# A change to a kernel

A Trainium2 kernel in raw Bass. Each change is traced through the code before it is run; then its result is given, and at the end why.

## The inputs

From the reference program:

~~~python
kernel_name = 'mk_gnn_preln_d4_gnn_r16_606a63'
~~~

The reference program's inputs, by name, type and shape:

~~~text
x: float32 [3125, 64]
src: int32 [100000]
dst: int32 [100000]
edge_type_8: int32 [100000]
edge_weight: float32 [100000]
edge_weight_n2: float32 [100000]
L0_gnn_W: float32 [64, 64]
L0_gnn_b: float32 [64]
L0_gnn_deg_coeff: float32 [2]
L0_gnn_coeff_param: float32 [3]
L0_gnn_scale_param: float32 [1]
L1_gnn_W_self: float32 [64, 64]
L1_gnn_b_self: float32 [64]
L1_gnn_W: float32 [8, 64, 64]
L1_gnn_att_src: float32 [8, 64]
L1_gnn_att_dst: float32 [8, 64]
L1_gnn_bias: float32 [8, 64]
L2_gnn_We1: float32 [128, 128]
L2_gnn_be1: float32 [128]
L2_gnn_We2: float32 [128, 1]
L2_gnn_be2: float32 [1]
L2_gnn_Wn1: float32 [192, 128]
L2_gnn_bn1: float32 [128]
L2_gnn_Wn2: float32 [128, 64]
L2_gnn_bn2: float32 [64]
L3_gnn_W_l: float32 [64, 256]
L3_gnn_b_l: float32 [256]
L3_gnn_W_r: float32 [64, 256]
L3_gnn_b_r: float32 [256]
L3_gnn_att: float32 [4, 64]
L3_gnn_bias_gat: float32 [64]
L3_gnn_gamma1: float32 [64]
L3_gnn_beta1: float32 [64]
L3_gnn_W1: float32 [64, 256]
L3_gnn_b1: float32 [256]
L3_gnn_W2: float32 [256, 64]
L3_gnn_b2: float32 [64]
L3_gnn_gamma2: float32 [64]
L3_gnn_beta2: float32 [64]
~~~

## The kernel

This version passes the check below. Parts that the changes do not touch are left out, as marked.

~~~python
from contextlib import ExitStack
import concourse.bass as bass
from concourse import mybir
ALU = mybir.AluOpType
ACT = mybir.ActivationFunctionType
AX = mybir.AxisListType
F32 = mybir.dt.float32
I32 = mybir.dt.int32
BF16 = mybir.dt.bfloat16
P = 128
N = 3125
NT = 25
NP = P * NT
# ... lines 14 to 16 left out
T = 784
EP = P * T
EL = E - (P - 1) * T
NG = T // K
LOOPS = NG // 2
D = 64
R = 8
H = 4
HD = H * D
HID = 128
FF = 256
NB = 5
NBATCH = NT // NB
# ... lines 30 to 50 left out
STEPS3 = 7
READS3 = 3
# ... lines 53 to 56 left out
        self.engine, self.count = engine, {}
    def done(self, instruction, semaphore):
        self.count[semaphore.name] = self.count.get(semaphore.name, 0) + 1
        instruction.then_inc(semaphore, 1)
        self.engine.wait_ge(semaphore, self.count[semaphore.name])
class Beats:
    def __init__(self, engine, semaphore, each):
        self.engine, self.semaphore, self.each, self.g, self.k = engine, semaphore, each, 0, each
    def group(self, g):
        assert self.k == self.each, (self.semaphore.name, self.k)
        self.g, self.k = g, 0
    def add(self, instruction):
        instruction.then_inc(self.semaphore, 1)
        self.k += 1
    def wait(self, back=0):
        value = self.g * self.each + (self.k - back)
        if not isinstance(value, int) or value > 0:
            self.engine.wait_ge(self.semaphore, value)
    def done(self, instruction):
        self.add(instruction)
        self.wait()
# ... lines 78 to 83 left out
def quads(engine, body, apart=0):
# ... lines 85 to 101 left out
def gnn_program(nc, x, src, dst, etype, adj_v, deg_v, w0, b0, deg_coeff, coeff_param, scale_param,
# ... lines 103 to 105 left out
    with ExitStack() as ctx:
        def sb(name, shape, dt=F32):
            return ctx.enter_context(nc.sbuf_tensor(name, shape, dt))
        def sem(name):
            return ctx.enter_context(nc.semaphore(name))
# ... lines 111 to 118 left out
        spill1, spill3 = dram("spill1", [EP, D]), dram("spill3", [EP, HD])
        state1, state2, state3 = (
            dram(f"state{n}", [EP + 1 + P, width]) for n, width in ((1, D), (2, 2 * D), (3, D)))
        betas = dram("betas", [EP + 1, 2 * R])
# ... lines 123 to 137 left out
        zidx, eidx = sb("zidx", [P, NT], I32), sb("eidx", [P, NT], I32)
# ... lines 139 to 142 left out
        xn, hn, agg = (sb(n, [P, NT, D]) for n in ("xn", "hn", "agg"))
        lnv = sb("lnv", [P, 4, NT])
        per_dst, limit, rnv = sb("per_dst", [P, TILES]), sb("limit", [P, TILES]), sb("rnv", [P, 2, TILES])
        hst = sb("hst", [P, NB, D])
        hT_full = sb("hT", [P, NB, P])
# ... lines 148 to 159 left out
        sc = sb("sc", [P, 16])
        w0_sb, wself_full, wrel_full = sb("w0_sb", [D, 2, D]), sb("wself_sb", [P, D]), sb("wrel_sb", [P, R, D])
        we1_full, wlr_full, wa_full = sb("we1_sb", [P, 2, HID]), sb("wlr_sb", [P, 2, HD]), sb("wa", [P, 2, R])
# ... lines 163 to 172 left out
        psum = ctx.enter_context(nc.psum_tensor("psum", [P, 8, 512], F32))
# ... lines 174 to 188 left out
        def bank(b, n=1):
            return psum[:, b:b + n, :].rearrange("p a b -> p (a b)")
# ... lines 191 to 194 left out
        row, row_at, row_loads, at = {}, {}, [], 0
# ... lines 196 to 231 left out
        g1, ds = quad(25200, D), area(12600, T, 2 * R)
# ... lines 233 to 247 left out
        beta_n = area(10600, NT, 2 * R)
        prod1 = area(2000, NB * R, D).rearrange("p (j r) c -> p j r c", r=R)
        red1 = area(4700, NB, D)
        tb2 = area(0, NB, W2)
        bn_rows = area(1000, NT, HID)
        g2, z2, hold2 = quad(0, W2), quad(6200, HID), area(10300, HID)
        pr2, e2, m2, st2 = area(10500, K, HID), area(11600, 4, K), pair(11700, D), pair(12800, 2 * D)
        agg2 = area(0, NT, 2 * D)
# ... lines 256 to 258 left out
        g3, z3, hold3 = quad(0, W3), quad(8400, W3), area(16800, W3)
# ... lines 260 to 270 left out
        tab_out = sem("tab_out")
        rows_out = sem("rows_out")
        put_out = sem("put_out")
# ... lines 274 to 288 stand in the diff
        plus_in, plus_out = sem("plus_in"), sem("plus_out")
        hot, counted, tallied, indices = (sem(n) for n in ("hot", "counted", "tallied", "indices"))
        to_spread, spread_up = sem("to_spread"), sem("spread_up")
        root_in, root_out = sem("root_in"), sem("root_out")
        staged, turned, lifted, mixed, taken = (sem(n) for n in ("staged", "turned", "lifted", "mixed", "taken"))
        mixed_a, taken_a = sem("mixed_a"), sem("taken_a")
# ... lines 295 to 301 stand in the diff
            sem(n) for n in ("blocks_set", "columns_up", "spread0", "alike_set", "gained", "taken0", "apart"))
        squared, norms_up, piece_up, piece_set, turned0, due_set = (
# ... lines 304 to 309 left out
        filled3, summed3, work3, scored = (sem(n) for n in ("filled3", "summed3", "work3", "scored"))
# ... lines 311 to 317 left out
        def need(engine, semaphore, value):
            if not isinstance(value, int) or value > 0:
                engine.wait_ge(semaphore, value)
# ... lines 321 to 327 stand in the diff
            return not isinstance(j, int) or j >= n
        def before_of(g, s, uses, back=1):
# ... lines 330 to 332 left out
        def batches(engine, body):
            body(0)
            with engine.Fori(1, NBATCH) as b:
                body(b)
        def parts(s):
            return ((0, 3, mixed_a, taken_a, {1: 0, 2: 5, 5: 10}[s]), (3, NB, mixed, taken, 5 * s))
        def batches_ahead(engine, prepare, body, early=False, finish=None):
# ... lines 340 to 354 left out
        def group_rows(table, g, groups=1):
            return table[0:EP, :].rearrange(by_edge, t=T)[:, bass.ds(g * K, groups * K), :]
# ... lines 357 to 374 left out
        def _(sp):
# ... lines 376 to 425 left out
            def table1(b):
                sp.wait_ge(taken, 5 + b + 1)
                sp.sem_inc(turns, 1)
                sp.dma_start(tab1.rearrange("(p i r) c -> p i r c", i=NT, r=R)[:, bass.ds(b * NB, NB), :, :], tb1).then_inc(tab_out, 16)
            batches(sp, table1)
            sp.wait_ge(taken, 2 * NBATCH)
# ... lines 432 to 434 left out
            sp.wait_ge(put_out, 16 * 1 * NT)
# ... lines 436 to 442 stand in the diff
                    ring_load("1a", g, s, (got[s], uses[0] * 16 * K))
                if late(g, 3):
                    spill1a(g - 3, (s - 3) % 4, before_of(g, s, uses, 3)[0])
            quads(sp, load1a)
            for g in range(NG - 3, NG):
                spill1a(g, g % 4, g // 4)
            def table2(b):
                sp.wait_ge(taken, 15 + b + 1)
# ... lines 451 to 456 stand in the diff
            def load_group(n, put_rows, rows, filled_to, summed, g, s, uses):
                again = not isinstance(g, int) or g >= 4
                ring_load(n, g, s, *(((got[s], (uses[0] + past(n, s)) * 16 * K),) if again else ()))
                if again:
                    sp.wait_ge(filled_to, (g - 3) * K + 1)
# ... lines 462 to 468 stand in the diff
                sp.sem_inc(turns, 1)
                sp.dma_start(tab3.rearrange(by_node, i=NT)[:, bass.ds(b * NB, NB), :], tb3[:, bass.ds(b * NB, NB), :]).then_inc(tab_out, 16)
# ... lines 471 to 474 left out
            sp.wait_ge(tab_out, 16 * (1 + 3 * NBATCH))
            quads(sp, lambda g, s, uses: load_group("3a", put3, z3, filled3, summed3, g, s, uses))
            def load3c(g, s, uses):
                if not isinstance(g, int) or g >= 4:
                    sp.wait_ge(made3, (g - 3) * KD)
# ... lines 480 to 486 stand in the diff
            for lo, hi in ((0, SPREAD), (SPREAD, NV)):
                sp.dma_start(out.rearrange(by_node, i=NT)[lo:hi, :, :], xn[lo:hi, :, :]).then_inc(result_out, 16)
            sp.wait_ge(result_out, 32)
        @block.gpsimd
        def _(pool):
            tally = Tally(pool)
# ... lines 493 to 508 left out
            tally.done(pool.iota(node_trash[:, :], pattern=[[1, NT]], base=EP, channel_multiplier=NT,
                                 allow_small_or_imprecise_dtypes=True), consts)
            for full in (hT_full, wrel_full, we1_full, wlr_full, wa_full, wla_full):
# ... lines 512 to 517 stand in the diff
                pool.sem_inc(turns, 1)
            def put(n, table, rows, batch=None):
                for i in range(NT) if batch is None else range(batch * NB, batch * NB + NB):
                    pool.indirect_dma_start(out=table[:, :], out_offset=bass.IndirectOffsetOnAxis(ap=zidx[:, i:i + 1], axis=0),
                                            in_=rows[:, i, :], in_offset=None).then_inc(put_out, 16)
            def hold(n, table, rows, index=dst0[:, 0:1]):
                pool.indirect_dma_start(out=rows, out_offset=None, in_=table[:, :],
                                        in_offset=bass.IndirectOffsetOnAxis(ap=index, axis=0)).then_inc(hold_in, 16)
            def gather(n, table, rows, word, h):
                for k in range(K):
                    pool.indirect_dma_start(out=rows[:, h, k, :], out_offset=None, in_=table[:, :],
                                            in_offset=bass.IndirectOffsetOnAxis(ap=ring[:, h, word + k:word + k + 1], axis=0)
                                            ).then_inc(got[h], 16)
            def whole_segments(n, table, use, rows):
                last = bass.IndirectOffsetOnAxis(ap=open_end[:, :], axis=0)
                ready(*((states_out[s], 16 * states_before(n, s)) for s in range(4)))
                pool.indirect_dma_start(out=rows, out_offset=None, in_=table[:, :], in_offset=last).then_inc(open_moved, 16)
# ... lines 535 to 540 stand in the diff
                        ready((agg_in, 16 * (before + i)))
                    pool.indirect_dma_start(out=rows[:, i, :], out_offset=None, in_=table[:, :],
                                            in_offset=bass.IndirectOffsetOnAxis(ap=index[:, i:i + 1], axis=0)).then_inc(agg_in, 16)
            def add0(w):
                ready((apart, w * 2 + 3))
                for u in range(GW):
# ... lines 547 to 549 left out
                    for k in range(K):
                        pool.indirect_dma_start(out=weights0[:, :], out_offset=bass.IndirectOffsetOnAxis(ap=words0[:, g, k:k + 1], axis=0),
                                                in_=words0f[:, g, K + k:K + k + 1], in_offset=None).then_inc(added[u], 16)
# ... lines 553 to 566 left out
                put(1, put1, dn1, b)
            ready((rows_out, 16 * 1))
# ... lines 569 to 584 stand in the diff
            def gather2(g, s, uses):
                ready((ring_in[s], (uses[0] + past("2", s)) * 16 + 16),
                      *(((summed2, g - 3), (made2, g - 3)) if not isinstance(g, int) or g >= 4 else ()))
# ... lines 588 to 594 stand in the diff
            ready((rows_out, 16 * 3), (tab_out, 16 * (1 + 3 * NBATCH)), (put_out, 16 * 3 * NT))
# ... lines 596 to 602 stand in the diff
            def messages3(g, s, uses):
                ready((loaded[s], uses[0] * 16 + 16 * (1 + after(3, s))), *(((heads3, g - 1),) if late(g, 2) else ()))
# ... lines 605 to 614 left out
        def _(act):
# ... lines 616 to 645 left out
            with nc.allow_non_contiguous_dma(reason="bias columns"):
                act.dma_start(colb[:, 0:1], bn1.unsqueeze(1)).then_inc(params_in, 16)
                act.dma_start(colb[:, 1:3], b_f1.rearrange("(a p) -> p a", a=2)).then_inc(params_in, 16)
                for half in range(2):
                    act.dma_start(colb[half * D:(half + 1) * D, 3:4], b0.unsqueeze(1)).then_inc(params_in, 16)
# ... lines 651 to 656 stand in the diff
                    need(act, mixed, 5 * s + b)
                else:
                    act.wait_ge(hidden, read)
                act.activation(hT[:, :, :], bank(6, 2)[0:D, 0:BC].rearrange("d (j n) -> d j n", n=P), ACT.Copy).then_inc(lifted, 1)
            def lift_only(s):
                batches(act, lambda b: lift(s, b))
            deviation(0)
            lift_only(0)
            act.wait_ge(taken, NBATCH)
            act.dma_start(tab0.rearrange(by_node, i=NT), wh).then_inc(tab_out, 16)
            act.wait_ge(norms_up, 1)
            act.activation(per_src, bank(0, 7)[:, 0:NP], ACT.Sqrt).then_inc(norm_out, 1)
# ... lines 669 to 688 left out
            act.activation(ds[:, :, 0:R], f1.rearrange("p r t -> p t r"), ACT.Copy).then_inc(soft_exp, 1)
            act.wait_ge(soft_exp, 3)
# ... lines 691 to 697 stand in the diff
            def messages1(g, s, use, again):
                act.wait_ge(loaded[s], use * 16 + 16)
                if again:
                    act.wait_ge(filled1, (g - 3) * K + 1)
                    act.wait_ge(states_out[s], use * 16)
# ... lines 703 to 705 left out
            def keep1c(g, s):
                act.wait_ge(filled1, g * K + K)
                act.dma_start(group_rows(state1, g), y1[:, s, :, :]).then_inc(states_out[s], 16)
# ... lines 709 to 722 left out
            def keep_states(use, work, run, table, rows, g, s, uses):
# ... lines 724 to 727 left out
                act.dma_start(group_rows(table, g, 2), rows[:, s:s + 2, :, :].rearrange("p a k d -> p (a k) d")).then_inc(states_out[s], 16)
            def pass_sums(use, work, run, reset, table, rows):
                def marks_and_states(g, s, uses):
# ... lines 731 to 735 left out
                    act.activation(reset[:, s:s + 2, :, 1:K], over(marks.unsqueeze(2), P, 2, D, K - 1), ACT.Copy).then_inc(resets, 1)
                    if late(g, 2):
                        keep_states(use, work, run, table, rows, g - 2, (s - 2) % 4, before_of(g, s, uses, 2))
                act.wait_ge(weights_set, use + 1)
# ... lines 740 to 747 stand in the diff
            def gate(g, s, uses):
                h = s % 2
# ... lines 750 to 752 left out
                act.activation(e2[:, 2 + h, :], e2[:, h, :], ACT.Sigmoid, bias=par[:, 6:7]).then_inc(gate2, 1)
# ... lines 754 to 760 left out
            def lift2(b):
                lift(4, b, read=b)
                act.wait_ge(turned_m, b + 1)
                act.activation(mT2, bank(4, 2)[:, 0:BC], ACT.Copy).then_inc(lifted_m, 1)
                act.wait_ge(hidden, b + 1)
# ... lines 766 to 784 stand in the diff
                act.wait_ge(mixed, 30 + b)
                for c in range(2):
# ... lines 787 to 793 stand in the diff
            pe.wait_ge(consts, 8)
            for n, rows in ((0, keyt), (1, baset)):
# ... lines 796 to 830 left out
            def products(s, body, finish=None):
                batches_ahead(pe, lambda b: turn(s, b), body, finish=finish)
            def mix(s, b, main, narrow=None, cut=True):
                pe.wait_ge(lifted, 5 * s + b + 1)
                def product(j, at, rhs):
                    width = rhs.shape[1]
                    return pe.matmul(bank(0, 6)[:, at + j * width:at + (j + 1) * width], lhsT=hT_full[:, j, :], rhs=rhs, start=True, stop=True)
                for lo, hi, done, used, base in parts(s) if cut else ((0, NB, mixed, taken, 5 * s),):
                    need(pe, used, base + b)
                    if narrow is not None and lo == 0:
                        for j in range(NB):
                            product(j, 5 * 512, narrow)
                    for j in range(lo, hi):
                        mm = product(j, 0, main)
                    mm.then_inc(done, 1)
            def spread(column, b, at):
                return pe.matmul(bank(b)[:, at:at + P], lhsT=over(column, P, P), rhs=ident[:, :], start=True, stop=True)
# ... lines 848 to 903 left out
            def dots0(at, c):
# ... lines 905 to 907 left out
                for half in range(2):
                    side, lo = slice(half * D, half * D + D), (2 * c + half) * NP // 8
# ... lines 910 to 920 left out
            for half in range(2):
# ... lines 922 to 924 left out
                    mm = pe.matmul(bank(0, 4)[side, i * D:(i + 1) * D], lhsT=by_place[:, i, :], rhs=ident[side, side], start=True, stop=True)
# ... lines 926 to 934 stand in the diff
            def spread1_of(u, h):
                if late(u, 2):
# ... lines 937 to 959 left out
            carry(3, heads[:, :], R)
# ... lines 961 to 967 stand in the diff
                pe.wait_ge(filled, g * steps + K)
                if not isinstance(g, int) or g >= 2:
# ... lines 970 to 1049 left out
        def _(dve):
            tally = Tally(dve)
            def step(instruction):
                tally.done(instruction, vec)
            def spread(ap, *shape):
                return ap.to_broadcast(list(shape))
# ... lines 1056 to 1177 left out
            def norm_relu(n):
                col = [lnv[:, k, :] for k in range(4)]
                step(dve.tensor_reduce(col[0], xn[:, :, :], AX.X, ALU.add))
                step(dve.scalar_tensor_tensor(out=hn[:, :, :], in0=spread(col[0].unsqueeze(2), P, NT, D), scalar=-1.0 / D, in1=xn[:, :, :],
                                              op0=ALU.mult, op1=ALU.add))
                step(dve.tensor_tensor(agg[:, :, :], hn[:, :, :], hn[:, :, :], ALU.mult))
                step(dve.tensor_reduce(col[1], agg[:, :, :], AX.X, ALU.add))
                dve.sem_inc(root_in, 1)
                dve.wait_ge(root_out, n + 1)
# ... lines 1187 to 1192 stand in the diff
            def node_phase(s, rows, body):
                batches_ahead(dve, lambda b: stage(s, b, rows), body, early=True)
            def product(first, n, width):
                return bank(0, 6)[:, first:first + n].rearrange("p (j c) -> p j c", c=width)
# ... lines 1197 to 1200 left out
            def nodes0(b):
                dve.wait_ge(mixed, b + 1)
# ... lines 1203 to 1254 left out
            def fill(beats, rows, first, g, s, k):
# ... lines 1256 to 1258 left out
                before = rows[:, s, k - 1, :] if k else first if isinstance(g, int) and g == 0 else rows[:, (s - 1) % 4, K - 1, :]
# ... lines 1260 to 1285 left out
            for rows, folded in ((wlr_sb[:, :, :], wla), (sides_b, att_b)):
                n = rows.shape[0]
                prod = area(22800, 2, HD)[0:n, :, :]
# ... lines 1289 to 1294 stand in the diff
                    dve.wait_ge(cells_in[place], at // 3 * 16 + 16)
                dve.scalar_tensor_tensor(out=cells[:, place, columns], in0=per_src[:, columns], scalar=limit[:, ORDER[at]:ORDER[at] + 1],
# ... lines 1297 to 1303 left out
            def similarity0(at, c):
                weights = cells[:, at % 3, c * NP // 4:(c + 1) * NP // 4].rearrange("p (b n) -> p b n", b=2)
# ... lines 1306 to 1393 left out
            def over_partitions(use, source, width, op):
# ... lines 1395 to 1402 left out
                rows, flag = bank(0)[0:width, 0:P], flag[0:width, :]
# ... lines 1404 to 1461 left out
            def sum_in(beats, run, values, g, s):
                beats.group(g)
                beats.wait()
                before = zero[:, 0:D] if isinstance(g, int) and g == 0 else run[:, (s - 1) % 4, :, K - 1]
                beats.add(dve.scalar_tensor_tensor(out=values[:, :, 0], in0=before, scalar=mark(ns, g, 0), in1=values[:, :, 0],
                                                   op0=ALU.mult, op1=ALU.add))
            def sum_up(use, beats, run, reset, values, g, s, uses):
# ... lines 1469 to 1471 left out
                beats.wait()
# ... lines 1473 to 1481 left out
            dve.wait_ge(filled1, NG * K)
            over_partitions(4, y1, D, "sum")
# ... lines 1484 to 1496 stand in the diff
                    n = hi - lo
# ... lines 1498 to 1526 stand in the diff
            def relu2(g, h):
                beats2.group(g)
                beats2.wait()
# ... lines 1530 to 1532 left out
            def reduce2(g, h):
                beats2.wait()
                need(dve, gate2, g - 1 if not isinstance(g, int) else max(g - 1, 0))
                beats2.add(dve.tensor_reduce(e2[:, h, :], pr2, AX.X, ALU.add))
            def sum2(g, s, uses, k):
                h = s % 2
                if k == 0:
                    scans2.group(g)
                    dve.wait_ge(made2, g + 1)
                    if late(g, 2):
                        before = (s - 2) % 4
                        dve.wait_ge(states_out[before], (before_of(g, s, uses, 2)[0] + (1 + states_before(1, before))) * 16)
                start = isinstance(g, int) and g == 0 and k == 0
                prior = st2[:, h, k - 1, :] if k else st2[:, 1 - h, K - 1, :]
                scans2.wait(1 if k else 0)
# ... lines 1548 to 1550 left out
                scans2.wait(1)
                scans2.add(dve.scalar_tensor_tensor(out=st2[:, h, k, D:2 * D], in0=lowest[:, :] if start else prior[:, D:2 * D],
# ... lines 1553 to 1559 stand in the diff
                        relu2(g - 2, s % 2)
                    if late(g, 2) and k == 3:
# ... lines 1562 to 1578 left out
            dve.sem_inc(c_scan, 1)
            dve.wait_ge(c_back, 6)
            step(dve.tensor_copy(cin[:, :], bank(1)[:, 0:2 * D]))
            dve.sem_inc(c_in, 1)
# ... lines 1583 to 1585 left out
            dve.sem_inc(ended, 1)
            step(dve.tensor_tensor(xn[:, :, :], xn[:, :, :], hn[:, :, :], ALU.add))
# ... lines 1588 to 1594 stand in the diff
                beats2n.group(b)
                dve.wait_ge(mixed, 20 + b + 1)
                red = area(9000, NB, D)
                beats2n.done(dve.tensor_tensor(red, bank(2)[:, 0:NB * D].rearrange("p (j c) -> p j c", c=D),
                                               spread(row["bn2"].unsqueeze(1), P, NB, D), ALU.add))
# ... lines 1600 to 1606 stand in the diff
                at = bass.ds(b * NB, NB)
                for lo, hi, done, used, base in parts(5):
# ... lines 1609 to 1624 left out
            def relu3(g, h, part):
                if part == 0:
                    beats3.group(g)
                    dve.wait_ge(summed3, g + 1)
# ... lines 1629 to 1632 left out
            def reduce3(part):
                columns = slice(part * K // 4, (part + 1) * K // 4)
                beats3.wait(part)
                beats3.add(dve.tensor_reduce(rs3[:, columns, :], pr3[:, columns, :].rearrange("p k (h c) -> p k h c", c=D), AX.X, ALU.add))
            def linear3(g, s):
                beats3.add(dve.tensor_tensor(zl3, g3[:, s, :, HD:W3], z3[:, s, :, HD:W3], ALU.add))
            def score3(g):
# ... lines 1640 to 1646 stand in the diff
                        score3(g - 3)
                    if late(g, 2):
# ... lines 1649 to 1656 left out
            for g in (NG - 2, NG - 1):
# ... lines 1658 to 1660 left out
                for part in range(4):
                    reduce3(part)
# ... lines 1663 to 1669 stand in the diff
                dve.sem_inc(soft_in, 1)
            segment_totals(8, score, f3, H, "sum", ns[:, :], lambda: nl[:, :], spare3, lambda: first_last[:, :], ready=lambda r: dve.wait_ge(soft_exp, 3 + r + 1))
# ... lines 1672 to 1674 left out
            dve.sem_inc(ended, 1)
            step(dve.memset(reset3[:, :, :, 0:1], 0.0))
            makes3, sums3 = Beats(dve, made3, KD), Beats(dve, work3c, 2)
            dve.sem_inc(weights_set, 1)
# ... lines 1679 to 1699 left out
            dve.wait_ge(work3c, NG * 2)
            over_partitions(10, run3, D, "sum")
            dve.wait_ge(open_moved, 80)
            step(dve.tensor_tensor(open_sum[:, 0:D], open_sum[:, 0:D], cin[:, 0:D], ALU.add))
# ... lines 1704 to 1710 stand in the diff
                def over_nodes(rows, use):
                    step(dve.tensor_reduce(col[0], rows.rearrange("p i c -> p c i"), AX.X, ALU.add))
                    dve.sem_inc(to_spread, 1)
                    dve.wait_ge(spread_up, 3 + use + 1)
                over_nodes(agg[:, :, :], 2 * n)
                step(dve.tensor_scalar(col[1], bank(0)[:, 0:D], 1.0 / N, None, ALU.mult))
                step(dve.tensor_tensor(agg[:, :, :], agg[:, :, :], spread(col[1].unsqueeze(1), P, NT, D), ALU.subtract))
                step(dve.tensor_tensor(cg, agg[:, :, :], agg[:, :, :], ALU.mult))
# ... lines 1719 to 1725 stand in the diff
                if beta:
                    step(dve.tensor_tensor(agg[:, :, :], agg[:, :, :], spread(row[beta].unsqueeze(1), P, NT, D), ALU.add))
            batch_norm(0, "gamma1", "beta1")
            beats3n = Beats(dve, node_vec[6], 1)
            def nodes3b(b):
                beats3n.group(b)
                dve.wait_ge(mixed, 30 + b + 1)
                beats3n.done(dve.tensor_tensor(red3, bank(4)[:, 0:NB * D].rearrange("p (j c) -> p j c", c=D),
                                               spread(row["b_f2"].unsqueeze(1), P, NB, D), ALU.add))
                dve.tensor_tensor(agg[:, bass.ds(b * NB, NB), :], agg[:, bass.ds(b * NB, NB), :], red3, ALU.add).then_inc(taken, 1)
            node_phase(6, agg, nodes3b)
            dve.wait_ge(taken, 7 * NBATCH)
# ... lines 1738 to 1758 left out
~~~

## The check

Each version is built for the chip and then run in the instruction-level simulator with its race detector on. The run must end, and the outputs must be finite and agree with the reference within bounds. A version can fail by a data race, a semaphore race, a deadlock, NaN or inf, wrong values, a read of memory that it has not written, or a refusal by the build. The simulator fills memory that was never written with NaN and refuses most reads of bytes that still belong to an earlier tile.

## Change 1, to the kernel above

~~~diff
--- before.py
+++ after.py
@@ -274,15 +274,16 @@
         hold_in = sem("hold_in")
         ring_in = [sem(f"ring_in{s}") for s in range(4)]
         loaded = [sem(f"loaded{s}") for s in range(4)]
-        rows_in = {n: [sem(f"rows_in{n}_{h}") for h in range(w)] for n, w in (("2", 4), ("3a", 4))}
         got = [sem(f"got{s}") for s in range(4)]
-        kept = {n: [sem(f"kept{n}_{h}") for h in range(w)] for n, w in (("1a", 4), ("3a", 4))}
+        kept = [sem(f"kept{s}") for s in range(4)]
         states_out = [sem(f"states_out{s}") for s in range(4)]
         added = [sem(f"added{u}") for u in range(GW)]
         cells_in = [sem(f"cells_in{s}") for s in range(3)]
         ds_in, beta_out = sem("ds_in"), sem("beta_out")
         open_moved = sem("open_moved")
         agg_in = sem("agg_in")
+        loops_in, arrived = ([sem(f"{name}{b}") for b in range(NBATCH)] for name in ("loops_in", "arrived"))
+        rows_up = sem("rows_up")
         result_out = sem("result_out")
         padded, zeroed, consts = sem("padded"), sem("zeroed"), sem("consts")
         vec, turns = sem("vec"), sem("turns")
@@ -295,7 +296,7 @@
         staged_m, hidden, hidden_up, lifted_m, turned_m = sem("staged_m"), sem("hidden"), sem("hidden_up"), sem("lifted_m"), sem("turned_m")
         flags_read = sem("flags_read")
         BACKWARD = (1, 3, 7, 9)
-        node_vec = {n: sem(f"node_vec{n}") for n in range(1, 7)}
+        node_vec = {n: sem(f"node_vec{n}") for n in (1, 2, 3, 4, 6)}
         norm_in, norm_out = sem("norm_in"), sem("norm_out")
         wa_set = sem("wa_set")
         blocks_set, columns_up, spread0, alike_set, gained, taken0, apart = (
@@ -321,7 +322,7 @@
         def groups_at(s):
             return (NG - s + 3) // 4
         def after(n, s):
-            return groups_at(s) if n == 3 else 0
+            return {1: 0, "2": 1, "3a": 2, 3: 3}[n] * groups_at(s)
         def past(n, s):
             return {"1a": 0, "2": 1, "3a": 2}[n] * groups_at(s)
         def late(j, n):
@@ -436,7 +437,7 @@
             sp.dma_start(ds, put1[0:EP, :].rearrange(by_edge, t=T)).then_inc(ds_in, 16)
             def spill1a(g, s, use):
                 sp.wait_ge(got[s], use * 16 * K + 16 * K)
-                sp.dma_start(group_rows(spill1, g), g1[:, s, :, :]).then_inc(kept["1a"][s], 16)
+                sp.dma_start(group_rows(spill1, g), g1[:, s, :, :]).then_inc(kept[s], 16)
                 clear_columns(sp, put3, g * K, K, 2, zero3_out)
             def load1a(g, s, uses):
                 if late(g, 4):
@@ -451,6 +452,7 @@
                 sp.sem_inc(turns, 1)
                 sp.dma_start(tab2.rearrange(by_node, i=NT)[:, bass.ds(b * NB, NB), :], tb2).then_inc(tab_out, 16)
             batches(sp, table2)
+            sp.wait_ge(rows_up, NBATCH)
             sp.dma_start(rows2.rearrange(by_node, i=NT), bn_rows).then_inc(rows_out, 16)
             sp.wait_ge(put_out, 16 * 2 * NT)
             sp.wait_ge(rows_out, 16 * 2)
@@ -462,7 +464,7 @@
                     sp.wait_ge(summed, g - 3)
                     if n == "3a":
                         sp.wait_ge(work3, (g - 4) * STEPS3 + READS3)
-                sp.dma_start(rows[:, s, :, :], group_rows(put_rows, g)).then_inc(rows_in[n][s], 16)
+                sp.dma_start(rows[:, s, :, :], group_rows(put_rows, g)).then_inc(loaded[s], 16)
             quads(sp, lambda g, s, uses: load_group("2", put2, z2, filled2, summed2, g, s, uses))
             def table3(b):
                 sp.wait_ge(taken, 25 + b + 1)
@@ -480,7 +482,7 @@
                     sp.wait_ge(made3b, g - 3)
                 sp.dma_start(gc3[:, s, :, :], group_rows(spill3, g)).then_inc(loaded[s], 16)
             for s in range(4):
-                sp.wait_ge(kept["3a"][s], 16 * groups_at(s))
+                sp.wait_ge(kept[s], 16 * 2 * groups_at(s))
             sp.wait_ge(scored, NG)
             quads(sp, load3c)
             sp.wait_ge(result_set, 1)
@@ -512,6 +514,7 @@
                 tally.done(pool.memset(full[D:P, :, :], 0.0), consts)
             for full in (wself_full, wn1h_full, wf1_full):
                 tally.done(pool.memset(full[D:P, :], 0.0), consts)
+            tally.done(pool.memset(hT_full[D:D + 1, :, :], 1.0), consts)
             def ready(*waits):
                 for semaphore, value in waits:
                     need(pool, semaphore, value)
@@ -535,6 +538,10 @@
                 ready((ended, use))
                 pool.indirect_dma_start(out=table[:, :], out_offset=last, in_=rows, in_offset=None).then_inc(open_moved, 16)
                 ready((open_moved, 32 * n))
+            def collect_batches(table, index, rows, landed):
+                for i in range(NT):
+                    pool.indirect_dma_start(out=rows[:, i, :], out_offset=None, in_=table[:, :],
+                                            in_offset=bass.IndirectOffsetOnAxis(ap=index[:, i:i + 1], axis=0)).then_inc(landed[i // NB], 16)
             def collect(n, table, index, rows, before=None):
                 for i in range(NT):
                     if before is not None and i and i % NB == 0:
@@ -569,16 +576,15 @@
             hold(1, rows1, dinit1)
             ready((tab_out, 16 * (1 + 1 * NBATCH)))
             def gather1(g, s, uses):
-                ready((ring_in[s], uses[0] * 16 + 16), *(((kept["1a"][s], uses[0] * 16),) if late(g, 4) else ()))
+                ready((ring_in[s], uses[0] * 16 + 16), *(((kept[s], uses[0] * 16),) if late(g, 4) else ()))
                 gather("1a", tab1, g1, M_REL, s)
             quads(pool, gather1)
             whole_segments(1, state1, 1, open_sum[:, 0:D])
             ready((beta_out, 16))
-            collect(1, betas, eidx, beta_n, before=0)
-            ready((agg_in, 16 * NT))
-            collect(1, state1, eidx, agg)
+            collect_batches(betas, eidx, beta_n, loops_in)
+            collect_batches(state1, eidx, agg, arrived)
             for b in range(NBATCH):
-                ready((taken, 15 + b + 1))
+                ready((rows_up, b + 1))
                 put(2, put2, bn_rows, b)
             ready((rows_out, 16 * 2), (tab_out, 16 * (1 + 2 * NBATCH)), (put_out, 16 * 2 * NT))
             hold(2, rows2, hold2)
@@ -588,7 +594,7 @@
                 gather("2", tab2, g2, M_SRC, s)
             quads(pool, gather2)
             whole_segments(2, state2, 2, open_sum[:, 0:2 * D])
-            collect(2, state2, eidx, agg2, before=2 * NT)
+            collect(2, state2, eidx, agg2, before=0)
             for b in range(NBATCH):
                 ready((taken, 25 + b + 1), *(((zero3_out, 16 * NG),) if b == 0 else ()))
                 put(3, put3, xr_rows, b)
@@ -596,7 +602,7 @@
             hold(3, rows3, hold3)
             def gather3(g, s, uses):
                 ready((ring_in[s], (uses[0] + past("3a", s)) * 16 + 16),
-                      *(((summed3, g - 3), (work3, (g - 4) * STEPS3 + READS3), (kept["3a"][s], uses[0] * 16)) if not isinstance(g, int) or g >= 4 else ()))
+                      *(((summed3, g - 3), (work3, (g - 4) * STEPS3 + READS3), (kept[s], (uses[0] + groups_at(s)) * 16)) if not isinstance(g, int) or g >= 4 else ()))
                 gather("3a", tab3, g3, M_SRC, s)
             quads(pool, gather3)
             pool.wait_ge(weights_set, 2)
@@ -651,6 +657,10 @@
             def deviation(n):
                 act.wait_ge(root_in, n + 1)
                 act.activation(lnv[:, 2, :], lnv[:, 1, :], ACT.Sqrt, bias=sc[:, 13:14], scale=1.0 / D).then_inc(root_out, 1)
+            def deviation_of(use, b):
+                act.wait_ge(root_in, use + 1)
+                at = bass.ds(b * NB, NB)
+                act.activation(lnv[:, 2, at], lnv[:, 1, at], ACT.Sqrt, bias=sc[:, 13:14], scale=1.0 / D).then_inc(root_out, 1)
             def lift(s, b, read=None):
                 act.wait_ge(turned, 5 * s + b + 1)
                 if read is None or isinstance(b, int) and b == 0:
@@ -691,7 +701,7 @@
             act.dma_start(betas[0:EP, :].rearrange(by_edge, t=T), ds).then_inc(beta_out, 16)
             act.wait_ge(weights_set, 1)
             def load1c(g, s, uses):
-                act.wait_ge(kept["1a"][s], uses[0] * 16 + 16)
+                act.wait_ge(kept[s], uses[0] * 16 + 16)
                 if late(g, 4):
                     act.wait_ge(made1, g - 3)
                 act.dma_start(gc1[:, s, :, :], group_rows(spill1, g)).then_inc(loaded[s], 16)
@@ -740,8 +750,16 @@
                 quads(act, marks_and_states)
                 keep_states(use, work, run, table, rows, NG - 2, (NG - 2) % 4, ((NG - 2) // 4, (NG - 2) // 2))
             lift_only(2)
-            deviation(2)
-            lift_only(3)
+            def ends2(b):
+                act.wait_ge(mixed, 15 + b + 1)
+                halves = bank(0, 6)[:, 0:NB * 2 * HID].rearrange("p (j c) -> p j c", c=2 * HID)
+                act.activation(bn_rows[:, bass.ds(b * NB, NB), :], halves[:, :, HID:2 * HID], ACT.Copy).then_inc(rows_up, 1)
+            for b in range(NBATCH):
+                deviation_of(2 + b, b)
+                if b:
+                    ends2(b - 1)
+                lift(3, b)
+            ends2(NBATCH - 1)
             def keep2(g, s):
                 act.wait_ge(scan2, g * 2 * K + 2 * K)
                 act.dma_start(group_rows(state2, g), st2[:, s % 2, :, :]).then_inc(states_out[s], 16)
@@ -766,19 +784,19 @@
                 act.wait_ge(mixed, 20 + b)
                 act.activation(hidT2, bank(0, 2)[:, 0:BC], ACT.Relu, bias=colb[:, 0:1]).then_inc(hidden_up, 1)
             batches(act, lift2)
-            deviation(3)
+            deviation(7)
             lift_only(5)
             def keep3a(g, s, uses):
                 act.wait_ge(got[s], (uses[0] + past("3a", s)) * 16 * K + 16 * K)
-                act.dma_start(group_rows(spill3, g), g3[:, s, :, 0:HD]).then_inc(kept["3a"][s], 16)
+                act.dma_start(group_rows(spill3, g), g3[:, s, :, 0:HD]).then_inc(kept[s], 16)
             quads(act, keep3a)
             for s in range(4):
-                act.wait_ge(kept["3a"][s], 16 * ((NG - s + 3) // 4))
+                act.wait_ge(kept[s], 16 * 2 * groups_at(s))
             for r in range(H):
                 act.wait_ge(soft_in, 3 + r + 1)
                 act.activation(score[:, r, :], score[:, r, :], ACT.Exp).then_inc(soft_exp, 1)
             pass_sums(1, work3c, run3, reset3, state3, st3)
-            act.wait_ge(root_in, 5)
+            act.wait_ge(root_in, 9)
             act.activation(bnv[:, 3, :], bnv[:, 2, :], ACT.Sqrt).then_inc(root_out, 1)
             def lift3(b):
                 lift(6, b, read=NBATCH + 2 * b)
@@ -787,7 +805,7 @@
                     act.wait_ge(hidden, NBATCH + 2 * b + c + 1)
                     act.activation(hid3[:, c, :], bank(2 * c, 2)[:, 0:BC], ACT.Relu, bias=colb[:, 1 + c:2 + c]).then_inc(hidden_up, 1)
             batches(act, lift3)
-            act.wait_ge(root_in, 6)
+            act.wait_ge(root_in, 10)
             act.activation(bnv[:, 3, :], bnv[:, 2, :], ACT.Sqrt).then_inc(root_out, 1)
         @block.tensor
         def _(pe):
@@ -926,9 +944,9 @@
                 mm.then_inc(turned0, 1)
                 pe.wait_ge(turned0, half + 4)
             pe.wait_ge(sums_taken, 1)
-            pe.wait_ge(wa_set, 4)
+            pe.wait_ge(wa_set, 6)
             wrel_all = wrel_full[:, :, :].rearrange("d r f -> d (r f)")
-            pe.wait_ge(consts, 19)
+            pe.wait_ge(consts, 20)
             products(1, lambda b: mix(1, b, wrel_all, wa_full[:, :, :].rearrange("d a r -> d (a r)")))
             pe.wait_ge(taken, 2 * NBATCH)
             pe.wait_ge(split1, 1)
@@ -961,7 +979,11 @@
             carry(4, y1[:, (NG - 1) % 4, K - 1, :], D)
             pe.wait_ge(c_in, 5)
             products(2, lambda b: mix(2, b, wrel_all, wself_full[:, :]))
-            products(3, lambda b: mix(3, b, we1_full[:, :, :].rearrange("d a f -> d (a f)"), cut=False))
+            def mix2(b):
+                need(pe, rows_up, b)
+                mix(3, b, we1_full[:, :, :].rearrange("d a f -> d (a f)"), cut=False)
+            products(3, mix2)
+            pe.wait_ge(rows_up, NBATCH)
             pe.wait_ge(taken, 4 * NBATCH)
             def add_up(n, rows_of, banks, per_bank, width, g, s, uses, filled, steps, used, each, reads, summed):
                 pe.wait_ge(got[s], (uses[0] + past(n, s)) * 16 * K + 16 * K)
@@ -1187,6 +1209,19 @@
                 step(dve.reciprocal(col[3], col[2]))
                 step(dve.scalar_tensor_tensor(out=hn[:, :, :], in0=hn[:, :, :], scalar=0.0, in1=spread(col[3].unsqueeze(2), P, NT, D),
                                               op0=ALU.max, op1=ALU.mult))
+            def norm_batch(use, b):
+                at = bass.ds(b * NB, NB)
+                col = [lnv[:, k, at] for k in range(4)]
+                step(dve.tensor_reduce(col[0], xn[:, at, :], AX.X, ALU.add))
+                step(dve.scalar_tensor_tensor(out=hn[:, at, :], in0=spread(col[0].unsqueeze(2), P, NB, D), scalar=-1.0 / D, in1=xn[:, at, :],
+                                              op0=ALU.mult, op1=ALU.add))
+                step(dve.tensor_tensor(agg[:, at, :], hn[:, at, :], hn[:, at, :], ALU.mult))
+                step(dve.tensor_reduce(col[1], agg[:, at, :], AX.X, ALU.add))
+                dve.sem_inc(root_in, 1)
+                dve.wait_ge(root_out, use + 1)
+                step(dve.reciprocal(col[3], col[2]))
+                step(dve.scalar_tensor_tensor(out=hn[:, at, :], in0=hn[:, at, :], scalar=0.0, in1=spread(col[3].unsqueeze(2), P, NB, D),
+                                              op0=ALU.max, op1=ALU.mult))
             def stage(s, b, rows):
                 need(dve, turned, 5 * s + b)
                 dve.tensor_scalar(hst[:, :, :], rows[:, bass.ds(b * NB, NB), :], 1.0, None, ALU.mult).then_inc(staged, 1)
@@ -1289,6 +1324,11 @@
                 step(dve.scalar_tensor_tensor(out=prod, in0=rows, scalar=SLOPE, in1=spread(row["att"][0:n, :].unsqueeze(1), n, 2, HD),
                                               op0=ALU.mult, op1=ALU.mult))
                 tally.done(dve.tensor_reduce(folded[:, :, :], prod.rearrange("p a (h c) -> p a h c", c=D), AX.X, ALU.add), wa_set)
+            dve.wait_ge(consts, 20)
+            for r in range(R):
+                step(dve.tensor_tensor(row["b_self"], row["b_self"], row["bias_rel"][:, r * D:(r + 1) * D], ALU.add))
+            for weights, bias in ((wself_full[D:D + 1, :], row["b_self"][D:D + 1, :]), (we1_full[D:D + 1, 1, :], row["be1"][D:D + 1, :])):
+                tally.done(dve.tensor_copy(weights, bias), wa_set)
             def weigh0(at, c):
                 place, columns = at % 3, slice(c * NP // 4, (c + 1) * NP // 4)
                 if c == 0:
@@ -1484,13 +1524,11 @@
             dve.wait_ge(open_moved, 16)
             step(dve.tensor_tensor(open_sum[:, 0:D], open_sum[:, 0:D], cin[:, 0:D], ALU.add))
             dve.sem_inc(ended, 1)
-            for r in range(R):
-                step(dve.tensor_tensor(row["b_self"], row["b_self"], row["bias_rel"][:, r * D:(r + 1) * D], ALU.add))
-            beats1n = Beats(dve, node_vec[2], 8)
+            beats1n = Beats(dve, node_vec[2], 11)
             def nodes1b(b):
                 beats1n.group(b)
                 at = bass.ds(b * NB, NB)
-                dve.wait_ge(agg_in, b * 16 * NB + 16 * NB)
+                dve.wait_ge(loops_in[b], 16 * NB)
                 beats1n.done(dve.reciprocal(beta_n[:, at, 0:R], beta_n[:, at, 0:R]))
                 beats1n.done(dve.tensor_tensor(beta_n[:, at, 0:R], beta_n[:, at, 0:R], beta_n[:, at, R:2 * R], ALU.mult))
                 for lo, hi, done, used, base in parts(2):
@@ -1498,29 +1536,38 @@
                     dve.wait_ge(done, base + b + 1)
                     if lo == 0:
                         beats1n.done(dve.tensor_tensor(xn[:, at, :], xn[:, at, :], product(5 * 512, NB * D, D), ALU.add))
-                        beats1n.done(dve.tensor_tensor(xn[:, at, :], xn[:, at, :], spread(row["b_self"].unsqueeze(1), P, NB, D), ALU.add))
                     beats1n.done(dve.tensor_tensor(prod1[:, lo:hi, :, :], bank(lo, n).rearrange("p (j r c) -> p j r c", r=R, c=D),
                                                    spread(beta_n[:, bass.ds(b * NB + lo, n), 0:R].unsqueeze(3), P, n, R, D), ALU.mult))
-                    beats1n.done(dve.tensor_reduce(red1[:, lo:hi, :], prod1[:, lo:hi, :, :].rearrange("p j r c -> p j c r"), AX.X, ALU.add))
+                    for rows in (4, 2):
+                        beats1n.done(dve.tensor_tensor(prod1[:, lo:hi, 0:rows, :], prod1[:, lo:hi, 0:rows, :], prod1[:, lo:hi, rows:2 * rows, :], ALU.add))
+                    beats1n.done(dve.tensor_tensor(red1[:, lo:hi, :], prod1[:, lo:hi, 0, :], prod1[:, lo:hi, 1, :], ALU.add))
                     own = xn[:, bass.ds(b * NB + lo, n), :]
                     dve.tensor_tensor(own, own, red1[:, lo:hi, :], ALU.add).then_inc(used, 1)
-            node_phase(2, hn, nodes1b)
+            stage(2, 0, hn)
+            for b in range(NBATCH):
+                if b < NBATCH - 1:
+                    stage(2, b + 1, hn)
+                nodes1b(b)
             dve.wait_ge(taken, 3 * NBATCH)
-            dve.wait_ge(agg_in, 16 * 2 * NT)
-            step(dve.tensor_tensor(xn[:, :, :], xn[:, :, :], agg[:, :, :], ALU.add))
-            norm_relu(2)
-            beats2t = Beats(dve, node_vec[3], 2)
+            beats2t = Beats(dve, node_vec[3], 1)
+            def arrive1(b):
+                at = bass.ds(b * NB, NB)
+                dve.wait_ge(arrived[b], 16 * NB)
+                step(dve.tensor_tensor(xn[:, at, :], xn[:, at, :], agg[:, at, :], ALU.add))
+                norm_batch(2 + b, b)
+                stage(3, b, hn)
             def nodes2(b):
                 beats2t.group(b)
-                dve.wait_ge(mixed, 15 + b + 1)
                 dve.wait_ge(tab_out, b * 16 + 16 * (1 + 1 * NBATCH))
-                halves = product(0, NB * 2 * HID, 2 * HID)
-                beats2t.add(dve.tensor_copy(tb2[:, :, 0:HID], halves[:, :, 0:HID]))
                 beats2t.add(dve.tensor_scalar(tb2[:, :, HID:W2], hn[:, bass.ds(b * NB, NB), :], 1.0, None, ALU.mult))
                 beats2t.wait()
-                dve.tensor_tensor(bn_rows[:, bass.ds(b * NB, NB), :], halves[:, :, HID:2 * HID], spread(row["be1"].unsqueeze(1), P, NB, HID),
-                                  ALU.add).then_inc(taken, 1)
-            node_phase(3, hn, nodes2)
+                dve.wait_ge(mixed, 15 + b + 1)
+                dve.tensor_copy(tb2[:, :, 0:HID], product(0, NB * 2 * HID, 2 * HID)[:, :, 0:HID]).then_inc(taken, 1)
+            arrive1(0)
+            for b in range(NBATCH):
+                if b < NBATCH - 1:
+                    arrive1(b + 1)
+                nodes2(b)
             dve.wait_ge(taken, 4 * NBATCH)
             dve.wait_ge(hold_in, 16 * (PIECES + 2))
             fills2, beats2, scans2 = Beats(dve, filled2, K), Beats(dve, work2, 2), Beats(dve, scan2, 2 * K)
@@ -1553,7 +1600,7 @@
                                                     scalar=mark(neg, g, k), in1=m2[:, h, k, :],
                                                     op0=ALU.add, op1=ALU.max))
             def edges2(g, s, uses):
-                dve.wait_ge(rows_in["2"][s], uses[0] * 16 + 16)
+                dve.wait_ge(loaded[s], uses[0] * 16 + 16 * (1 + after("2", s)))
                 for k in range(K):
                     fill(fills2, z2, hold2, g, s, k)
                     if late(g, 2) and k == 1:
@@ -1588,7 +1635,7 @@
             beats2n = Beats(dve, node_vec[4], 1)
             def stage2(b):
                 need(dve, turned_m, b)
-                dve.wait_ge(agg_in, b * 16 * NB + 16 * (2 * NT + NB))
+                dve.wait_ge(agg_in, b * 16 * NB + 16 * NB)
                 dve.tensor_scalar(mst2, agg2[:, bass.ds(b * NB, NB), :], 1.0, None, ALU.mult).then_inc(staged_m, 1)
                 stage(4, b, hn)
             def nodes2b(b):
@@ -1600,7 +1647,7 @@
                 dve.tensor_tensor(xn[:, bass.ds(b * NB, NB), :], xn[:, bass.ds(b * NB, NB), :], red, ALU.add).then_inc(taken, 1)
             batches_ahead(dve, stage2, nodes2b, early=True)
             dve.wait_ge(taken, 5 * NBATCH)
-            norm_relu(3)
+            norm_relu(7)
             step(dve.tensor_scalar(rowb[:, 0:HD], row["att"], 1.0 - SLOPE, None, ALU.mult))
             att_relu = rowb[:, 0:HD]
             def nodes3(b):
@@ -1640,7 +1687,7 @@
                 dve.wait_ge(work3, g * STEPS3 + STEPS3)
                 dve.tensor_tensor(score[:, :, bass.ds(g * K, K)].rearrange("p h k -> p k h"), rs3, zl3, ALU.add).then_inc(scored, 1)
             def edges3(g, s, uses):
-                dve.wait_ge(rows_in["3a"][s], uses[0] * 16 + 16)
+                dve.wait_ge(loaded[s], uses[0] * 16 + 16 * (1 + after("3a", s)))
                 for k in range(K):
                     fill(fills3, z3, hold3, g, s, k)
                     if late(g, 3) and k == 0:
@@ -1663,7 +1710,7 @@
                 score3(g)
             dve.wait_ge(scored, NG)
             for s in range(4):
-                dve.wait_ge(kept["3a"][s], 16 * ((NG - s + 3) // 4))
+                dve.wait_ge(kept[s], 16 * 2 * groups_at(s))
             segment_totals(6, score, f3, H, "max", neg[:, :], lambda: neg_last[:, :], spare3, lambda: penalty(late3))
             for r in range(H):
                 step(dve.tensor_tensor(score[:, r, :], score[:, r, :], f3[:, r, :], ALU.subtract))
@@ -1704,7 +1751,7 @@
             dve.sem_inc(ended, 1)
             step(dve.tensor_tensor(hn[:, :, :], hn[:, :, :], spread(row["bias_gat"].unsqueeze(1), P, NT, D), ALU.add))
             step(dve.tensor_tensor(xn[:, :, :], xn[:, :, :], spread(row["beta2"].unsqueeze(1), P, NT, D), ALU.add))
-            dve.wait_ge(agg_in, 16 * 4 * NT)
+            dve.wait_ge(agg_in, 16 * 2 * NT)
             step(dve.scalar_tensor_tensor(out=agg[:, :, :], in0=agg[:, :, :], scalar=1.0 / H, in1=hn[:, :, :], op0=ALU.mult, op1=ALU.add))
             def batch_norm(n, gamma, beta):
                 col = [bnv[:, k, :] for k in range(6)]
@@ -1719,7 +1766,7 @@
                 over_nodes(cg, 2 * n + 1)
                 step(dve.tensor_scalar(col[2], bank(0)[:, 0:D], 1.0 / N, EPS, ALU.mult, ALU.add))
                 dve.sem_inc(root_in, 1)
-                dve.wait_ge(root_out, 5 + n)
+                dve.wait_ge(root_out, 9 + n)
                 step(dve.reciprocal(col[4], col[3]))
                 step(dve.tensor_tensor(col[4], col[4], row[gamma], ALU.mult))
                 step(dve.tensor_tensor(agg[:, :, :], agg[:, :, :], spread(col[4].unsqueeze(1), P, NT, D), ALU.mult))
~~~

### Trace

1. The hunks, in order.
 - Semaphores: `rows_in` and the keyed `kept` become `loaded[s]` and `kept[s]`. `loops_in`, `arrived` (5 each) and `rows_up` are added, and `node_vec[5]` goes.
 - `after` gains the bases 0, 1, 2, 3.
 - SP: spills and row loads are retargeted, and `rows2` waits on `rows_up`.
 - Pool: `hT_full[D:D+1]` is set to 1.0, `collect_batches` is added, `put(2)` waits on `rows_up`, `agg_in` is renumbered.
 - ACT: `deviation_of`, `ends2`, and an unrolled stage 3; root indices are renumbered.
 - PE: `wa_set` 6, `consts` 20, `mix2`.
 - DVE: `norm_batch`, biases copied into weight rows, `nodes1b` with 11 beats, `arrive1`, and a `nodes2` that copies only half of the PSUM result.

2. `loaded[s]` now takes loads 1c, 2, 3a and 3c. With n groups in slot s, the waits start at 16, 16(1+n), 16(1+2n) and 16(1+3n), matching `after`. Can increments of two phases mix? Load 2 comes after `sp.wait_ge(rows_up, NBATCH)`, hence after the pass-1 consumers. Load 3a comes after `table3` and `taken`, hence after DVE finished `edges2`. Load 3c waits `scored, NG`. Inside loads 2 and 3a, slot reuse for g >= 4 waits `filled_to, (g - 3) * K + 1`; for g = 4 that is K+1, after group 0's load was consumed. Ordered.

3. `kept[s]` counts n for 1a, then n for 3a. `gather3` waits `(uses[0] + groups_at(s)) * 16`; at g = 4, uses is 1, giving 16(n+1), the first 3a spill. The final waits are `16 * 2 * groups_at(s)`. `load1c` has consumed every 1a value on ACT before `keep3a` runs there. Counts agree.

4. `collect_batches`: i = 0..4 increment entry 0, and i = 20..24 increment entry 4, each reaching 80. DVE waits `16 * NB` = 80, the full total, so no partial sum passes. The Trainium skill's DMA page warns that DMAs sharing a semaphore can fill each other's count; waiting for the whole total closes that. `loops_in[b]` needs an integer b, and the new `for b in range(NBATCH)` gives one. `agg_in` then holds collect 2 (400) and the last collect (800): `stage2` waits 80..400 and the later wait is `16 * 2 * NT` = 800. The last collect is left out; the total agrees.

5. `state1` is now gathered into `agg` without waiting for the betas. Does DVE touch `agg` meanwhile? `nodes1b` uses `beta_n`, `prod1`, `red1` and `xn`. The next writer is `norm_batch`, after `dve.wait_ge(arrived[b], 16 * NB)` and the add that reads the slice. Safe.

6. Bias rows. Partitions D:P of the weights and of `hT_full` are cleared, then partition 64 of `hT_full` becomes 1, each through `tally.done`. DVE waits `consts, 20` and copies row 64 of `b_self` into `wself_full` and of `be1` into the second half of `we1_full`. Input and output share a start partition. PE waits `wa_set, 6` (4 plus 2) and `consts, 20`. Does the 1 disturb other products? `wrel`, `wa`, `wlr`, `wla`, `wn1h` and `wf1` keep a zero row 64, and `lift` writes only the first D partitions through `hT`. The load waits for the parameter rows are left out; `row["att"]` is already read just before.

7. `nodes1b`: two beta operations; part 0 has add, multiply, two folds and final add = 5; part 1 has 4. The total is 11, as in `Beats(dve, node_vec[2], 11)`. The folds for R = 8 are 0:4 += 4:8, then 0:2 += 2:4, then 0 + 1: all eight relations. `own` still ends with `used`. The bias enters through `wself_full`, so removing the old add keeps the sum.

8. Root numbering: uses 0, 1, then 2..6 for the batches, 7 for `norm_relu(7)`, then counts 9 and 10. ACT and DVE agree on each. In `norm_batch`, `step` has waited for the variance before `root_in`, so the bare increment is not early.

9. Does stage 3 deadlock? ACT runs dev(0), lift(0), dev(1), ends2(0), lift(1), and so on to dev(4), ends2(3), lift(4), ends2(4). DVE runs arrive(0), arrive(1), nodes2(0), arrive(2), and so on to arrive(4), nodes2(3), nodes2(4). At b = 1, `ends2(0)` needs `mixed` 16, which needs lift(0), already past; a PE that turns batch 1 first needs stage(3,1), which follows dev(1), also past. A middle trip, `mix2(2)`, needs `rows_up` 2 and `taken` 17, both from batch 1. The last trip adds no new edge. It progresses whether PE turns ahead or not.

10. `bn_rows` occupies words 1000..4199, over `prod1` at 2000..4559. Could ACT write while DVE still uses `prod1`? `ends2(0)` waits `mixed` 16, behind PE's turn, behind `staged`, behind `dve.wait_ge(taken, 3 * NBATCH)`. Ordered. Readers are `put(2)` after `rows_up` b+1 and `rows2` after `rows_up` 5. `tb2` ends at word 959. Its first operation is waited through `beats2t.wait()` and the second carries `taken`, so `table2` sees both halves.

11. PSUM: five products of 256 columns fill banks 0..2 (1280 columns). After `mixed` 15+b+1, DVE copies columns 0:HID of each j and ACT copies HID:2*HID. PE overwrites only after `rows_up` b and `taken` 15+b, and the next phase waits `rows_up` 5 and `taken` 20, so no write is unordered. Are the two reads ordered? No: each waits only for `mixed`, and both touch bank 0 on all quadrants. The Trainium skill's PSUM page states that ScalarE and VectorE reads of one bank and quadrant at once collide on the chip, reads against reads included. The check is a simulator with a race detector; these accesses are two reads of disjoint columns, with no conflicting write. Whether it counts a read pair as a bank conflict is not shown by the code, so this stays a real hazard on silicon and the open risk here.

12. New operands: the ACT copy reads PSUM fp32 and writes SBUF fp32; each DVE operation has at most one PSUM input; Pool stays in SBUF. All are legal.

13. Weighing: counters, beats, bias rows and area reuse all close. The riskiest new access is the ACT read in `ends2` beside the DVE `tensor_copy` on banks 0..2. Against PE writes it is closed by `need(pe, rows_up, b)`; against the other read it is not closed. Should that pair be reported, the failure would be a bank conflict under B. Since no write is unordered and the values are right, a pass is the likelier forecast.

Verdict before the run: it passes the check (chance of passing: 64 in 100).

### Result

The version failed with a data race.

~~~text
PsumBankConflict: PSUM bank conflict (core 0): Activation READ(psum) and the earlier DVE READ(psum) both use PSUM bank 0, partitions 0-31, and nothing orders them: the earlier instruction is DVE instruction #3917 and engine Activation is only synchronized with DVE instructions through #3912.
Prior Instruction I-15024 : DVE TensorCopy wait:S[mixed]>=16 out=[dt.float32@arena_set:[[27780, 128], [192, 5], [1, 128]]] in=[dt.float32@psum_set:[[4096, 128], [256, 5], [1, 128]]]  update:S[taken]++1
Current Instruction I-6755 : ACT Activation wait:S[mixed]>=16 out=[dt.float32@arena_set+1000:[[27780, 128], [1, 640]]] in=[dt.float32@psum_set+128:[[4096, 128], [256, 5], [1, 128]], 0, 1, 0] func=ActivationFunctionType.Copy  update:S[rows_up]++1
~~~

## Trying a fix

Step 11 found it: DVE #3917 is the `tensor_copy` in `nodes2`, and the Activation read is `ends2`, both released by `mixed` 16 on bank 0. A repair can order the pair; `taken` 15+b+1, raised by that copy, does so without a new semaphore.

~~~diff
--- before.py
+++ after.py
@@ -753,4 +753,5 @@
             def ends2(b):
                 act.wait_ge(mixed, 15 + b + 1)
+                act.wait_ge(taken, 15 + b + 1)
                 halves = bank(0, 6)[:, 0:NB * 2 * HID].rearrange("p (j c) -> p j c", c=2 * HID)
                 act.activation(bn_rows[:, bass.ds(b * NB, NB), :], halves[:, :, HID:2 * HID], ACT.Copy).then_inc(rows_up, 1)
~~~

ACT now reads banks 0 to 2 only after the DVE copy of the same batch, and the next copy follows `rows_up` through `mix2`. The new edge adds no cycle: `nodes2(b)` needs `arrive1(b + 1)`, whose `deviation_of` precedes `ends2(b)`, and `lift(3, b)` is past too. The next `taken` increment follows the counted one. What remains is a second fault hidden behind this early stop, in pass 2 or the renumbered counts. Chance of passing: 80 in 100.

The patched version passed the check.

The run confirms that the added `taken` wait orders the two reads and that the rest passes the check; the patched version was not run on a chip. The patch cures the fault and gives up the overlap of the two copies. A wait in `nodes2` for `rows_up` b+1 before its copy is another place to mend. One detail of the forecast fails at the last batch: `if b < NBATCH - 1` leaves `nodes2(4)` no `arrive1(5)`.

## Why change 1 failed

The deciding rule comes from the message: an unordered pair of reads by two engines on one bank and partition group is a conflict, although the columns are disjoint. The Trainium skill's PSUM page agrees, and measured error 1004 and wrong data for such a pair, so overlapping reads would do harm on a chip. Before the change DVE read both halves itself, so no two engines read these banks in this phase.

The trace in hindsight. Step 11 reached the exact pair, with the right banks, and then let it go: "Whether it counts a read pair as a bank conflict is not shown by the code". It leaned on two reads of disjoint columns without a write going unreported.

The PSUM page cited in that step says that reads against reads are included and that disjoint columns of a bank still collide. With both waits printed as `mixed` 15+b+1 and no wait between the engines, a reported conflict was the likelier outcome before the run.

Step 13 rightly named this pair the riskiest access, but let the right values and the missing write outweigh it. A pair left unordered by the code in every batch called for a forecast of failure. The deciding recounts in steps 2, 3, 7 and 10 hold, and the patched version passed with those parts unchanged.

To carry over. When a change moves part of a PSUM read from one engine to another, list the banks and quadrants that each engine's access covers and find what orders them: a wait between the two engines, or a chain of waits through a third. A shared bank and quadrant with nothing that orders the two accesses is a conflict even for two reads of disjoint columns.
